# A change to a kernel

A Trainium2 kernel in raw Bass. Each change is traced through the code before it is run; then its result is given, and at the end why.

## The inputs

From the reference program:

~~~python
kernel_name = 'mk_macaron_d2_jaxref_r8_f25a0c'
~~~

The reference program's inputs, by name, type and shape:

~~~text
L0_attn_x: float32 [2, 1024, 128]
L0_attn_A_param: float32 [128]
L0_attn_B_vec: float32 [128]
L0_attn_C_vec: float32 [128]
L0_attn_D_vec: float32 [128]
L0_attn_W_proj: float32 [128, 128]
L0_attn_b_proj: float32 [128]
L0_attn_gamma: float32 [128]
L0_attn_beta: float32 [128]
L0_ffn_router_w: float32 [128, 16]
L0_ffn_router_b: float32 [16]
L0_ffn_gate_up_proj: float32 [16, 128, 256]
L0_ffn_gate_up_bias: float32 [16, 256]
L0_ffn_down_proj: float32 [16, 128, 128]
L0_ffn_down_bias: float32 [16, 128]
L1_attn_Wq: float32 [128, 128]
L1_attn_Wk: float32 [128, 128]
L1_attn_Wv: float32 [128, 128]
L1_attn_Wo: float32 [128, 128]
L1_attn_W_down_kv: float32 [128, 32]
L1_attn_W_up_k: float32 [32, 128]
L1_attn_W_up_v: float32 [32, 128]
L1_ffn_base_w: float32 [128, 128]
L1_ffn_base_b: float32 [128]
L1_ffn_gate_w: float32 [10, 128]
L1_ffn_lora_A: float32 [8, 16, 128]
L1_ffn_lora_B: float32 [8, 128, 16]
~~~

## The kernel

This version passes the check below. Parts that the changes do not touch are left out, as marked.

~~~python
import numpy as np
import concourse.bass as bass
from concourse import mybir
from contextlib import ExitStack
F32 = mybir.dt.float32
F32R = mybir.dt.float32r
ALU = mybir.AluOpType
ACT = mybir.ActivationFunctionType
AX = mybir.AxisListType
D = 128
NB, L = 2, 1024
T = NB * L
CH = 512
NC = T // CH
TPC = CH // 128
EPS = 1e-5
E0, TOP0 = 16, 4
E1, TOP1, TRUE1, RANK = 10, 2, 8, 16
LIMIT, ALPHA = 7.0, 1.702
GLU_AT_LIMIT = LIMIT / (1.0 + float(np.exp(-ALPHA * LIMIT)))
SENTINEL, TAKEN = 3.0e38, -3.0e38
LN_FFN0A, LN_SSM, LN_INNER, LN_FFN0B, LN_FFN1A, LN_ATTN, LN_FFN1B = range(7)
X_FFN0A, X_FFN0B, X_FFN1A, X_ATTN, X_FFN1B = range(5)
H, HD = 16, 8
LAT = 32
G4, HG = 4, 4
KB = L // 128
QC = L // CH
SCALE = float(np.float32(1.0) / (np.sqrt(np.float32(D)) + np.float32(1e-8)))
CLAMP = 1.0e4
DECAY = 0.01 * 0.01
VW = HD + 1
NP = 4
# ... lines 34 to 73 stand in the diff
ORDERS = {
# ... lines 75 to 87 stand in the diff
def nth(group, c):
    return group * NC + c + 1
def norm_at(n, c):
    return NORMS.index((n, c))
def nth_hi(n, c):
    return sum(m != LN_INNER for m, _ in NORMS[:norm_at(n, c) + 1])
# ... lines 94 to 100 stand in the diff
        def sb(name, shape, dt=F32):
            return ctx.enter_context(nc.sbuf_tensor(name, shape, dt))
        def sem(name):
            return ctx.enter_context(nc.semaphore(name))
        x = sb("x", [D, T])
        x_tok = sb("x_tok", [128, T // 128, D])
        xn_parts = sb("xn_parts", [D, 2, T], F32R)
        xn_hi, xn_lo = xn_parts[:, 0, :], xn_parts[:, 1, :]
        ident = sb("ident", [128, 128])
        raw_w = sb("raw_w", [128, E0 * 3 * D])
        w0_hi = sb("w0_hi", [128, E0, 3, D], F32R)
        w0_lo = sb("w0_lo", [128, E0, 3, D], F32R)
        b_gate = sb("b_gate", [128, E0])
        b_up = sb("b_up", [128, E0])
        b_up1 = sb("b_up1", [128, E0])
        early = sb("early", [128, 2, L])
        raw_s, pw = early[:, 0, :].rearrange("p (w d) -> p w d", d=D), early[:, 1, :]
        sq_hi = sb("sq_hi", [128, 8, D], F32R)
        sq_lo = sb("sq_lo", [128, 8, D], F32R)
        raw_r = sb("raw_r", [128, E0 + 16])
# ... lines 121 to 127 left out
        sel1 = sb("sel1", [2 * TRUE1, 128], F32R)
# ... lines 129 to 132 left out
        stats = sb("stats", [128, 2, TPC, 6])
# ... lines 134 to 139 left out
        logit = sb("logit", [128, 2, TPC, 20])
        logit1 = sb("logit1", [128, 2, TPC, 16])
        top8 = sb("top8", [128, 2, TPC, 8])
        taken = sb("taken", [128, 2, TPC, 20])
        shifted = sb("shifted", [128, 2, TPC, 16])
        expd = sb("expd", [128, 2, TPC, 16])
        picked = sb("picked", [128, 2, TPC, 16])
        denom = sb("denom", [128, 2, TPC])
        denom1 = sb("denom1", [128, 2, TPC])
        recip = sb("recip", [128, 2, TPC])
        share = sb("share", [128, 2, TPC, 16])
# ... lines 151 to 166 left out
        gelu = glu_s
        resid = sb("resid", [128, 2, CH])
# ... lines 169 to 172 left out
        gelu_hi, gelu_lo = gelu_parts[:, 0:2, :], gelu_parts[:, 2:4, :]
# ... lines 174 to 204 left out
        minus_c = sb("minus_c", [128, NB])
        out_t = resid
        out_recip = sb("out_recip", [128, TPC, HG])
        flat = raw_w[:, E0 * 3 * D - NP * 2 * CH:]
        gen_s, gen_pt, gen_decays = flat[:, 0:L], flat[:, L:2 * L], flat[:, 2 * L:4 * L - 128]
        gen_k = act_hi[:, 0:2, :].rearrange("p a t -> p (a t)")
        gen_q = act_hi[:, 2, 0:128]
        gen_v = tmp[:].rearrange("p a t -> p (a t)")[:, 0:KB * HG * VW].rearrange("p (k h v) -> p k h v", k=KB, h=HG)
        gen_decay = up[:].rearrange("p a t -> p (a t)")
        gen_heads = tmp[:, 1, CH - HG * HD:]
        gen_unscale, gen_recip, gen_spare = gen_small[:, 0:1], gen_small[:, 1:2], gen_small[:, 2:3]
        bank = ctx.enter_context(nc.psum_tensor("bank", [128, 8, CH], F32))
        T1, T2, LG, ST = (0, 1), 2, 5, 7
        Z, EW, OUT1 = 6, 3, 4
        G, U, S, O = 0, 1, (2, 3), 4
        SIDE_T1, SIDE_T2, SIDE = 5, 6, 7
        names = """x_loaded0 x_loaded1 x_loaded2 x_loaded3
            squares_loaded half_scaled squares_hi_ready squares_ready w_loaded0 w_loaded1 w_loaded2 w_loaded3
            small_loaded out_stored
            ident_loaded consts_ready pads_ready x_ready x_in_ready x_ssm_ready tok_in t1_ready stats_step stats_ready eps_step
# ... lines 225 to 231 stand in the diff
            z_ready z_copied ew_ready zs_ready zs_hi_ready zs_lo_ready out1_ready fin_ready out_copied
            cast_loaded prep_loaded stack0_loaded stack1_loaded stack2_loaded stack3_loaded
            kv_ready q_ready q_sq_ready q_decayed k_decayed kv_copied lat_ready lat_copied k_ready v_ready k_sq_ready
            k_hi_ready k_lo_ready v_copied q_hi_ready q_lo_ready norms_ready maxes_ready tops_ready
            tops_row bound_step bound_ready sqrt_ready minus_c_ready flag_ready neg_ready
            ao_ready ao_t_ready ao_hi_ready ao_lo_ready attn_out""".split()
        names += [f"{n}{b}" for b in range(NB) for n in
                  ("scored", "fixed", "exped", "pv_done", "ot_copied", "ot_ready",
                   "recip_ready", "normed")]
        names += """gen_staged gen_scored gen_unscaled gen_clipped gen_decayed gen_max gen_neg gen_probs
            gen_t gen_tc gen_pv gen_recip gen_out gen_table""".split()
        s = {n: sem(n) for n in names}
        block = ctx.enter_context(nc.Block())
        def chunk(c):
            return slice(c * CH, (c + 1) * CH)
        def t1_bank(n, c):
            return SIDE_T1 if n < LN_FFN1A else T1[norm_at(n, c) % 2]
        def t2_bank(n, c):
            return SIDE_T2 if n < LN_FFN1A else T2
        def logits_bank(r):
# ... lines 252 to 254 left out
        def side(engine, slot, chains, single={}):
# ... lines 256 to 258 left out
            for chain in ("in", "ssm"):
                for c in range(NC):
                    for name, step in STEPS[engine][chain].items():
                        if BASE[chain][c] + step == slot:
                            chains[chain][name](c)
        def skewed(phase, engine, ops, once={}):
            stage, order, at = STAGES[phase], ORDERS[phase][engine], ONCE.get(phase, {})
            for step in range(NC + max(stage.values())):
                for name in once:
                    if at[name] == step:
                        once[name]()
                for name in order:
                    if 0 <= step - stage[name] < NC:
                        ops[name](step - stage[name])
# ... lines 273 to 290 left out
        SMALL = [(raw_r[:, 0:E0], "router_w"), (raw_r[:, E0:E0 + E1], "gate_w"),
# ... lines 292 to 296 left out
        def _(sp):
            x_rows = io["x"].rearrange("(n p) d -> p n d", p=128)
            sp.dma_start(ident[:], io["ident"]).then_inc(s["ident_loaded"], 16)
            for c in range(NC):
# ... lines 301 to 311 left out
            def stack(g, to, part, slots, at):
                rows = slice(H * HD // G4 * g, H * HD // G4 * (g + 1))
                for slot in slots:
                    sp.dma_start(to[slot:128:SLOTS, :, at].bitcast(F32), part[rows].bitcast(F32))\
# ... lines 316 to 336 left out
            for c in range(NC):
# ... lines 338 to 340 left out
            sp.wait_ge(s["out_stored"], 16 * NC)
        @block.gpsimd
        def _(pool):
# ... lines 344 to 347 left out
            pool.memset(raw_r[:, E0 + E1:], 0.0)
            pool.memset(logit[:, :, :, E0:20], SENTINEL)
            pool.memset(logit1[:, :, :, E1:16], SENTINEL)
# ... lines 351 to 355 left out
            def norm(n, c):
# ... lines 357 to 360 left out
                pool.tensor_scalar(var_eps[:, k % 2, :], mean_var[:, k % 2, :, 1], EPS, None, ALU.add)\
# ... lines 362 to 365 left out
                pool.tensor_scalar(minus_mean[:, k % 2, :], mean_var[:, k % 2, :, 0], -1.0, None, ALU.mult)\
# ... lines 367 to 369 left out
                pool.tensor_tensor(offset[:, k % 2, :], minus_mean[:, k % 2, :], rstd[:, k % 2, :], ALU.mult)\
                    .then_inc(s["offset_ready"], 1)
            def ssm_y_z(c):
                b = c % 2
                hi = L - 1 - c * CH % L
                back = pw[:, hi - CH + 1:hi + 1][:, ::-1]
                pool.wait_ge(s["scan_ready"], c + 1)
                pool.tensor_tensor(ssm_y[:, b, :], ssm_sum[:, b * CH:(b + 1) * CH], back, ALU.mult)\
# ... lines 378 to 381 left out
                pool.tensor_tensor(ssm_z[:, b, :], xn_direct[:, b, :], ssm_y[:, b, :], ALU.add)\
                    .then_inc(s["y_ready"], 1)
            def ssm_lo(c):
# ... lines 385 to 387 left out
                pool.tensor_tensor(gelu_lo[:, c % 2, :], gelu[:, c % 2, :], gelu_hi[:, c % 2, :].bitcast(F32),
                                   ALU.subtract).then_inc(s["gelu_lo_ready"], 1)
            def ssm_out(c):
                pool.wait_ge(s["inner_scaled"], c + 1)
                pool.tensor_tensor(x[:, chunk(c)], tmp[:, c % 2, :], x[:, chunk(c)], ALU.add)\
# ... lines 393 to 410 left out
            chains = {"in": {"norm": lambda c: norm(LN_FFN0A, c)},
                      "ssm": {"norm": lambda c: norm(LN_SSM, c), "y": ssm_y_z, "gelu_lo": ssm_lo,
                              "inner_norm": lambda c: norm(LN_INNER, c), "add": ssm_out,
                              "b_norm": lambda c: norm(LN_FFN0B, c)}}
            single = {"split2_0": lambda: split_experts(2, 0), "split2_1": lambda: split_experts(2, 1),
                      "split2_2": lambda: split_experts(2, 2), "split3_0": lambda: split_experts(3, 0),
                      "split3_1": lambda: split_experts(3, 1), "split3_2": lambda: split_experts(3, 2),
                      "split_squares0": lambda: split_squares(0), "split_squares1": lambda: split_squares(1)}
# ... lines 419 to 422 left out
            skewed("ffn1a", "pool", {"norm": lambda c: norm(LN_FFN1A, c), "b_norm": lambda c: norm(LN_ATTN, c)})
# ... lines 424 to 427 left out
            skewed("ffn1b", "pool", {"norm": lambda c: norm(LN_FFN1B, c)})
        @block.scalar
        def _(eng):
            for dst, name in SMALL:
                eng.dma_start(dst, io[name]).then_inc(s["small_loaded"], 16)
            def split_small():
# ... lines 434 to 438 left out
                eng.activation(ab[:, 0:1], vecs[:, 0:1], ACT.Exp, scale=-1.0).then_inc(s["small_hi_ready"], 1)
            def split_squares():
                eng.wait_ge(s["squares_loaded"], 16)
                eng.activation(raw_s[:, 1, :], raw_s[:, 1, :], ACT.Copy, scale=0.5).then_inc(s["half_scaled"], 1)
# ... lines 443 to 449 left out
            def norm_rows(n, c):
                k = norm_at(n, c)
                b = k % 2
                tiles = (x_tok[:, TPC * c:TPC * (c + 1), :] if n == LN_FFN0A else
# ... lines 454 to 457 left out
                for t in range(TPC):
                    last = eng.activation(xt[:, b, t, :], tiles[:, t, :], ACT.Identity,
                                          bias=offset[:, b, t:t + 1], scale=rstd[:, b, t:t + 1])
# ... lines 461 to 464 left out
            def norm_hi(n, c):
# ... lines 466 to 468 left out
                if n == LN_SSM:
# ... lines 470 to 472 left out
                    eng.activation(xn_direct[:, c % 2, :], bank[:, t2_bank(n, c), :], ACT.Copy, scale=vecs[:, 3:4])
                eng.activation(dst, bank[:, t2_bank(n, c), :], ACT.Copy).then_inc(s["xn_hi_ready"], 1)
            def inner_scale(c):
                eng.wait_ge(s["t2_ready"], norm_at(LN_INNER, c) + 1)
                if c >= 2:
                    eng.wait_ge(s["x_ssm_ready"], c - 1)
                eng.activation(tmp[:, c % 2, :], bank[:, t2_bank(LN_INNER, c), :], ACT.Identity,
                               bias=vecs[:, 6:7], scale=vecs[:, 5:6]).then_inc(s["inner_scaled"], 1)
            def router_exp(r, c):
                kr = r * NC + c
                eng.wait_ge(s["shift_ready"], kr + 1)
                ne = E0 if r < 2 else E1
                eng.activation(expd[:, kr % 2, :, 0:ne], shifted[:, kr % 2, :, 0:ne], ACT.Exp)\
                   .then_inc(s["exp_ready"], 1)
            def router_out(r, c):
                kr = r * NC + c
                nr = 2 * E0 if r < 2 else 2 * TRUE1
                eng.wait_ge(s["score_psum_ready"], kr + 1)
                eng.activation(score_t[0:nr, chunk(c)], bank[0:nr, scores_bank(r), :], ACT.Copy)\
                   .then_inc(s["score_ready"], 1)
# ... lines 493 to 511 left out
            def ssm_gelu(c):
# ... lines 513 to 515 left out
                eng.activation(gelu[:, c % 2, :], ssm_z[:, c % 2, :], ACT.Gelu).then_inc(s["gelu_ready"], 1)
# ... lines 517 to 519 left out
                eng.activation(gelu_hi[:, c % 2, :], gelu[:, c % 2, :], ACT.Copy).then_inc(s["gelu_hi_ready"], 1)
            def lora_z(r, c):
                k = (r - 2) * NC + c
# ... lines 523 to 526 left out
            def lora_hi(r, c):
                k = (r - 2) * NC + c
# ... lines 529 to 537 left out
            def query_squares(c):
# ... lines 539 to 541 left out
                eng.activation(squares(c)[0], bank[:, attn_banks(c)[0], :], ACT.Square, scale=SCALE)\
                   .then_inc(s["q_sq_ready"], 1)
            def query_hi(c):
                eng.wait_ge(s["q_decayed"], 2 * c + 2)
                if c == 0:
                    eng.wait_ge(s["proj_ready"], NC)
# ... lines 548 to 555 left out
            def key_hi(c):
                if c == 0:
                    eng.wait_ge(s["y_ready"], NC)
# ... lines 559 to 636 left out
            def routed_norm(n, r):
                return {"rows": lambda c: norm_rows(n, c), "hi": lambda c: norm_hi(n, c),
                        "exp": lambda c: router_exp(r, c), "out": lambda c: router_out(r, c)}
            def lora(n, r):
                return {**routed_norm(n, r), "z_copy": lambda c: lora_z(r, c), "zs_hi": lambda c: lora_hi(r, c)}
# ... lines 642 to 646 left out
            chains = {"in": {**routed_norm(LN_FFN0A, 0), "take_in": take_in},
                      "ssm": {**routed_norm(LN_FFN0B, 1), "rows": lambda c: norm_rows(LN_SSM, c),
                              "copy": lambda c: norm_hi(LN_SSM, c), "gelu": ssm_gelu,
                              "inner_rows": lambda c: norm_rows(LN_INNER, c), "scale": inner_scale,
                              "b_rows": lambda c: norm_rows(LN_FFN0B, c)}}
# ... lines 652 to 660 left out
            skewed("ffn1a", "act", {**lora(LN_FFN1A, 2), "b_rows": lambda c: norm_rows(LN_ATTN, c),
# ... lines 662 to 664 left out
            skewed("ffn1b", "act", {**lora(LN_FFN1B, 3), "copy": out_copy})
        @block.vector
        def _(eng):
            def norm_stats(n, c):
                k = norm_at(n, c)
                b = k % 2
                if n == LN_FFN0A:
                    eng.wait_ge(s[f"x_loaded{c}"], 16)
                    if c >= 2:
                        eng.wait_ge(s["normalized"], k - 1)
                    tiles = x_tok[:, TPC * c:TPC * (c + 1), :]
                else:
                    eng.wait_ge(s["t1_ready"], nth_t1(n, c))
                    tiles = bank[:, t1_bank(n, c), :].rearrange("p (t d) -> p t d", d=D)
                for t in range(TPC):
                    last = eng.bn_stats(stats[:, b, t, :], tiles[:, t, :])
                last.then_inc(s["stats_step"], 1)
                eng.wait_ge(s["stats_step"], k + 1)
                for t in range(TPC):
                    last = eng.bn_aggr(mean_var[:, b, t, :], stats[:, b, t, :])
                last.then_inc(s["stats_ready"], 1)
            def norm_lo(n, c):
                eng.wait_ge(s["xn_hi_ready"], nth_hi(n, c))
                eng.tensor_tensor(xn_lo[:, chunk(c)], bank[:, t2_bank(n, c), :],
                                  xn_hi[:, chunk(c)].bitcast(F32), ALU.subtract).then_inc(s["xn_ready"], 1)
# ... lines 690 to 698 stand in the diff
                if moe:
                    eng.tensor_tensor(lg[:, b, :, 0:ne], by_lo, router_b[:, None, :].to_broadcast([128, TPC, E0]),
                                      ALU.add).then_inc(s["logit_half"], 1)
                else:
                    eng.tensor_copy(lg[:, b, :, 0:ne], by_lo).then_inc(s["logit_half"], 1)
                eng.wait_ge(s["logit_half"], kr + 1)
                eng.tensor_tensor(lg[:, b, :, 0:ne], lg[:, b, :, 0:ne], by_hi, ALU.add)\
                    .then_inc(s["logit_step"], 1)
                eng.wait_ge(s["logit_step"], kr + 1)
# ... lines 708 to 713 stand in the diff
                                      in_values=lg[:, b, t, :], imm_value=TAKEN)
                last.then_inc(s["taken_step"], 1)
# ... lines 716 to 742 stand in the diff
                    ins = eng.scalar_tensor_tensor(out=dst, in0=picked[:, b, :, 0:ne],
# ... lines 744 to 750 stand in the diff
                eng.wait_ge(s["small_hi_ready"], 3)
                eng.tensor_tensor(r_split[:, :, 1, :], raw_r[:].rearrange("p (r e) -> p r e", r=2),
                                  r_split[:, :, 0, :].bitcast(F32), ALU.subtract)
                eng.tensor_tensor(db_lo[:], raw_db[:], db_hi[:].bitcast(F32), ALU.subtract)
                eng.tensor_scalar(b_up1[:], b_up[:], 1.0, None, ALU.add).then_inc(s["small_ready"], 1)
            def ssm_powers():
                step = 0
                def then(ins):
                    nonlocal step
                    step += 1
                    ins.then_inc(s["prep_step"], 1)
                    eng.wait_ge(s["prep_step"], step)
                then(eng.tensor_scalar(ab[:, 1:2], ab[:, 0:1], 1.0, None, ALU.add))
                then(eng.reciprocal(ab[:, 2:3], ab[:, 1:2]))
                then(eng.tensor_tensor(ab[:, 3:4], vecs[:, 2:3], vecs[:, 1:2], ALU.mult))
                then(eng.tensor_scalar(ab[:, 4:5], vecs[:, 7:8], 0.5, None, ALU.mult))
                eng.tensor_tensor_scan(pw[:, 1:L], ab[:, 2:3].to_broadcast([128, L - 1]),
                                       zero1[:, 0:1].to_broadcast([128, L - 1]), 1.0, ALU.mult, ALU.add)\
                    .then_inc(s["ab_ready"], 1)
            def split_experts(g):
                raw = raw_w[:].rearrange("p (e w d) -> p e w d", e=E0, w=3)
                es = slice(E0 // 4 * g, E0 // 4 * (g + 1))
                eng.wait_ge(s["w0_hi_ready"], g + 1)
                eng.tensor_tensor(w0_lo[:, es], raw[:, es], w0_hi[:, es].bitcast(F32), ALU.subtract)\
                    .then_inc(s["w0_lo_ready"], 1)
            def expert(j):
                e = j % E0
                if up_on_act(j):
                    eng.wait_ge(s["up_ready"], j + 1)
                    eng.tensor_scalar(up[:, j % 2, :], up[:, j % 2, :], 1.0 - LIMIT, None, ALU.max)\
                        .then_inc(s["up_clipped"], 1)
                else:
                    eng.wait_ge(s["u_ready"], j + 1)
                    eng.tensor_scalar(up[:, j % 2, :], bank[:, U, :], b_up1[:, e:e + 1], 1.0 - LIMIT,
                                      ALU.add, ALU.max).then_inc(s["up_ready"], 1)
                eng.wait_ge(s["glu_ready"], j + 1)
                eng.wait_ge(s["s_ready"], j + 1)
                eng.scalar_tensor_tensor(out=bank[:, S[j % 2], :], in0=glu[:, j % 2, :], scalar=GLU_AT_LIMIT,
                                         in1=bank[:, S[j % 2], :], op0=ALU.min, op1=ALU.mult)\
                    .then_inc(s["glu_s_ready"], 1)
# ... lines 791 to 797 stand in the diff
                                         in1=bank[:, S[j % 2], :], op0=ALU.min, op1=ALU.mult)\
                    .then_inc(s["act_ready"], 1)
            def add_out(p):
                c = p % NC
                eng.wait_ge(s["down_done"], E0 * (p + 1))
                eng.tensor_tensor(x[:, chunk(c)], bank[:, O, :], x[:, chunk(c)], ALU.add)\
                    .then_inc(s["x_ready"], 1)
            def ssm_scan_in(c):
                n = LN_SSM
                at = c * CH % L
                b = c % 2
                eng.wait_ge(s["xn_hi_ready"], nth_hi(LN_SSM, c))
                eng.wait_ge(s["ab_ready"], 1)
                eng.scalar_tensor_tensor(out=ssm_in[:, b * CH:(b + 1) * CH], in0=bank[:, t2_bank(n, c), :],
                                         scalar=ab[:, 3:4], in1=pw[:, at:at + CH], op0=ALU.mult, op1=ALU.mult)\
                    .then_inc(s["xn_ready"], 1)
            def ssm_scan(c):
                at = c * CH % L
                b = c % 2
                eng.wait_ge(s["xn_ready"], nth_hi(LN_SSM, c))
# ... lines 818 to 820 left out
                eng.tensor_tensor_scan(ssm_sum[:, b * CH:(b + 1) * CH], ssm_in[:, b * CH:(b + 1) * CH],
                                       zero1[:, 0:1].to_broadcast([128, CH]), first, ALU.add, ALU.add)\
                    .then_inc(s["scan_ready"], 1)
            def ssm_resid(c):
                eng.wait_ge(s["proj_ready"], c + 1)
                if c >= 2:
                    eng.wait_ge(s["t1_ready"], nth_t1(LN_INNER, c - 2))
                eng.scalar_tensor_tensor(out=resid[:, c % 2, :], in0=bank[:, SIDE, :], scalar=vecs[:, 4:5],
                                         in1=xn[:, c % 2, :], op0=ALU.add, op1=ALU.add)\
                    .then_inc(s["resid_ready"], 1)
            def lora_scaled(r, c):
                k = (r - 2) * NC + c
                eng.wait_ge(s["z_copied"], k + 1)
                eng.wait_ge(s["ew_ready"], k + 1)
                if k >= 2:
                    eng.wait_ge(s["zs_lo_ready"], k - 1)
                eng.tensor_tensor(act[:, k % 2, :], glu[:, k % 2, :], bank[:, EW, :], ALU.mult)\
                    .then_inc(s["zs_ready"], 1)
            def lora_lo(r, c):
                k = (r - 2) * NC + c
                eng.wait_ge(s["zs_hi_ready"], k + 1)
                if k >= 2:
                    eng.wait_ge(s["out1_ready"], k - 1)
                eng.tensor_tensor(act_lo[:, k % 2, :], act[:, k % 2, :], act_hi[:, k % 2, :].bitcast(F32),
                                  ALU.subtract).then_inc(s["zs_lo_ready"], 1)
            def lora_out(r, c):
                k = (r - 2) * NC + c
                eng.wait_ge(s["out1_ready"], k + 1)
                eng.scalar_tensor_tensor(out=x[:, chunk(c)], in0=bank[:, OUT1, :], scalar=ab[:, 4:5],
                                         in1=x[:, chunk(c)], op0=ALU.add, op1=ALU.add)\
# ... lines 851 to 857 stand in the diff
            def query_decay(c):
                eng.wait_ge(s["q_ready"], c + 1)
                if c == 0:
                    eng.wait_ge(s["prep_loaded"], 16 * len(LATER))
                for i in range(2):
                    eng.scalar_tensor_tensor(out=q_f[:, i, :], in0=bank[:, attn_banks(c)[0], :], scalar=SCALE,
                                             in1=grow[:, 1 - i, place(c)], op0=ALU.mult, op1=ALU.mult)\
                        .then_inc(s["q_decayed"], 1)
            def query_lo(c):
                if c == 0:
                    eng.wait_ge(s["out1_ready"], NC)
                for i in range(2):
                    eng.wait_ge(s["q_hi_ready"], 2 * c + i + 1)
                    eng.tensor_tensor(q_lo[:, i, place(c)], q_f[:, i, :], q_hi[:, i, place(c)].bitcast(F32),
                                      ALU.subtract).then_inc(s["q_lo_ready"], 1)
            def key_decay(c):
                eng.wait_ge(s["k_sq_ready"], c + 1)
                for i in range(2):
                    eng.tensor_tensor(k_f[:, i, :], bank[:, attn_banks(c)[3], :], grow[:, i, place(c)], ALU.mult)\
# ... lines 877 to 883 left out
            def maxima(c):
                b = c // QC
                eng.wait_ge(s["norms_ready"], c + 1)
                for i in range(2):
                    last = eng.reduce_max(head_max[:, b, i, c % QC:c % QC + 1], bank[:, attn_banks(c)[2 * i], :],
                                          axis=AX.X)
# ... lines 890 to 908 left out
            def attn_bound(b):
                eng.wait_ge(s["maxes_ready"], QC * (b + 1))
                eng.tensor_reduce(tops[:, b, 0:2], head_max[:, b], axis=AX.X, op=ALU.max)\
                    .then_inc(s["bound_step"], 1)
                eng.wait_ge(s["bound_step"], b + 1)
                eng.tensor_tensor(tops[:, b, 2:3], tops[:, b, 0:1], tops[:, b, 1:2], ALU.mult)\
                    .then_inc(s["tops_ready"], 1)
                eng.wait_ge(s["tops_row"], b + 1)
                eng.reduce_max(bound[:, b, 0:1], bank[0:1, bound_bank(b), 0:128], axis=AX.X)\
# ... lines 918 to 922 left out
            def attn_fast(b):
# ... lines 924 to 930 left out
                def normalize(n):
                    g, qc = n // QC, n % QC
                    rows = bank[:, 6 + n % 2, :].rearrange("p (t j m) -> p t j m", t=TPC, j=HG)
                    eng.wait_ge(s[f"ot_ready{b}"], n + 1)
                    eng.reciprocal(out_recip[:], rows[:, :, :, HD]).then_inc(s[f"recip_ready{b}"], 1)
# ... lines 936 to 938 left out
                    ins = eng.tensor_tensor(place.rearrange("p t (j d) -> p t j d", j=HG), rows[:, :, :, 0:HD],
                                            out_recip[:, :, :, None].to_broadcast([128, TPC, HG, HD]), ALU.mult)
                    ins.then_inc(s[f"normed{b}"], 1)
                for u in range(UNITS):
                    g, qc, kb, hp = unit(u)
                    if kb // (CH // 128) == qc:
# ... lines 945 to 948 left out
                        eng.tensor_tensor(pair, pair, turned, ALU.mult)\
# ... lines 950 to 957 left out
            def attn_general(b):
# ... lines 959 to 961 left out
                for g in range(G4):
                    with eng.Fori(0, KB) as qb:
# ... lines 964 to 969 left out
                        for j in range(HG):
                            n = ((G4 * b + g) * KB + qb) * HG + j
                            eng.wait_ge(s["gen_scored"], n + 1)
                            eng.scalar_tensor_tensor(out=gen_s, in0=bank[:, 0:2, :].rearrange("p a q -> p (a q)"),
                                                     scalar=gen_unscale, in1=grow[:, 1, :],
                                                     op0=ALU.mult, op1=ALU.mult).then_inc(s["gen_unscaled"], 1)
# ... lines 976 to 979 left out
                            eng.tensor_tensor(gen_s, gen_s, gen_decay, ALU.mult)\
                                .then_inc(s["gen_decayed"], 1)
                            eng.wait_ge(s["gen_decayed"], n + 1)
                            eng.reduce_max(tops[:, b, 0:1], gen_s, axis=AX.X).then_inc(s["gen_max"], 1)
                            eng.wait_ge(s["gen_max"], n + 1)
                            eng.tensor_scalar(tops[:, b, 1:2], tops[:, b, 0:1], -1.0, None, ALU.mult)\
                                .then_inc(s["gen_neg"], 1)
                            eng.wait_ge(s["gen_pv"], n + 1)
                            eng.reciprocal(gen_recip, tops[:, b, 2:3]).then_inc(s["gen_recip"], 1)
                            eng.wait_ge(s["gen_recip"], n + 1)
                            eng.tensor_scalar(gen_heads[:, HD * j:HD * (j + 1)], bank[:, 4, 0:HD], gen_recip,
                                              None, ALU.mult).then_inc(s["gen_out"], 1)
# ... lines 992 to 1000 left out
            def attn_out(b):
                for c in range(QC * b, QC * (b + 1)):
                    eng.wait_ge(s["attn_out"], c + 1)
                    eng.tensor_tensor(x[:, chunk(c)], bank[:, out_bank(c), :], x[:, chunk(c)], ALU.add)\
# ... lines 1005 to 1025 left out
            chains = {"in": routed_norm(LN_FFN0A, 0),
                      "ssm": {**routed_norm(LN_FFN0B, 1), "stats": lambda c: norm_stats(LN_SSM, c),
                              "scan_in": ssm_scan_in, "scan": ssm_scan, "resid": ssm_resid,
                              "inner_stats": lambda c: norm_stats(LN_INNER, c),
                              "b_stats": lambda c: norm_stats(LN_FFN0B, c)}}
# ... lines 1031 to 1038 left out
            skewed("ffn1a", "dve", {**lora(LN_FFN1A, 2), "b_stats": lambda c: norm_stats(LN_ATTN, c),
                                    "b_lo": lambda c: norm_lo(LN_ATTN, c)},
# ... lines 1041 to 1044 left out
        def _(pe):
# ... lines 1046 to 1056 left out
            def norm_in(n, c, version):
                k = norm_at(n, c)
                if n == LN_INNER:
                    pe.wait_ge(s["resid_ready"], c + 1)
                elif n == LN_FFN0B:
# ... lines 1062 to 1064 left out
                if n < LN_FFN1A:
                    pe.wait_ge(s["x_in_ready"], NC)
                pe.wait_ge(s["normalized"], k if n < LN_FFN1A else k - 1)
                for t in range(TPC):
                    src = (resid[:, c % 2, 128 * t:128 * (t + 1)] if n == LN_INNER else
# ... lines 1070 to 1072 left out
            def norm_out(n, c):
# ... lines 1074 to 1076 left out
                if k >= 1:
                    last_n, last_c = NORMS[k - 1]
                    if last_n == LN_INNER:
# ... lines 1080 to 1085 left out
            def router_logits(r, n, c):
                kr = r * NC + c
# ... lines 1088 to 1090 left out
                if kr >= 1:
                    pe.wait_ge(s["logit_step"], kr)
                if r < 2:
                    side_free("logits", kr)
# ... lines 1095 to 1100 left out
            def router_scores(r, c):
                kr = r * NC + c
                nr = 2 * E0 if r < 2 else 2 * TRUE1
                pe.wait_ge(s["share_ready"], kr + 1)
                if kr >= 1:
                    pe.wait_ge(s["score_ready"], kr)
                if r < 2:
                    side_free("scores", kr)
                for t in range(TPC):
                    last = pe.transpose(bank[0:nr, scores_bank(r), 128 * t:128 * (t + 1)], share_hl[:, kr % 2, t, 0:nr], ident[:])
                last.then_inc(s["score_psum_ready"], 1)
            side_uses = sorted([(BASE["in"][c] + STEPS["pe"]["in"][name], c, name, c)
                                for c in range(NC) for name in ("logits", "scores")] +
                               [(BASE["ssm"][c] + STEPS["pe"]["ssm"][name], c, name, c if name == "proj" else NC + c)
                                for c in range(NC) for name in ("proj", "logits", "scores")])
            side_uses = [use[2:] for use in side_uses]
            side_read = {"logits": "logit_step", "scores": "score_ready", "proj": "resid_ready"}
            def side_free(name, i):
                at = side_uses.index((name, i))
# ... lines 1120 to 1122 left out
            def expert_in(j):
                e, c, f = j % E0, j // E0 % NC, j // E0 // NC
                at = chunk(c)
                if e == 0:
                    pe.wait_ge(s["xn_ready"], nth_hi(LN_FFN0A if f == 0 else LN_FFN0B, c))
# ... lines 1128 to 1142 left out
                if e == 0:
                    pe.wait_ge(s["score_ready"], nth(f, c))
                pe.matmul(bank[:, S[j % 2], :], sel0_all[:, e, :], score_all[:, at], start=True, stop=True)\
                  .then_inc(s["s_ready"], 1)
            def expert_down(j):
                e, c, slot = j % E0, j // E0 % NC, j % NACT
# ... lines 1149 to 1160 left out
            def ssm_proj(c):
                pe.wait_ge(s["squares_ready"], 2)
                pe.wait_ge(s["gelu_lo_ready"], c + 1)
                side_free("proj", c)
                split_matmul(bank[:, SIDE, :], sq_hi[:, 0, :], sq_lo[:, 0, :], gelu_hi[:, c % 2, :],
                             gelu_lo[:, c % 2, :], True, True).then_inc(s["proj_ready"], 1)
            def lora_front(r, c):
                k = (r - 2) * NC + c
# ... lines 1169 to 1175 left out
                pe.wait_ge(s["score_ready"], nth(r, c))
                pe.matmul(bank[:, EW, :], sel1[:], score_t[0:2 * TRUE1, at], start=True, stop=True)\
                  .then_inc(s["ew_ready"], 1)
            def lora_back(r, c):
                k = (r - 2) * NC + c
# ... lines 1181 to 1188 left out
            def routed_norm(n, r, version):
                return {"t1": lambda c: norm_in(n, c, version), "t2": lambda c: norm_out(n, c),
                        "logits": lambda c: router_logits(r, n, c), "scores": lambda c: router_scores(r, c)}
# ... lines 1192 to 1194 left out
            def keys_values(c):
                at, out = chunk(c), bank[:, attn_banks(c)[1], :]
                pe.wait_ge(s["xn_ready"], nth_hi(LN_ATTN, c))
                if c == 0:
                    pe.wait_ge(s["x_ready"], nth(X_FFN1A, NC - 1))
                elif c == 1:
                    pe.wait_ge(s["xn_ready"], nth_hi(LN_ATTN, NC - 1))
# ... lines 1202 to 1260 left out
            def attn_fast(b):
                def scores(u):
# ... lines 1263 to 1268 left out
                    for side, first, end in ((1, 0, before), (0, before, CH)):
                        for a in range(2):
                            if first < end:
                                j = 2 * hp + a
                                rows = slice(32 * j, 32 * (j + 1))
                                last = pe.matmul(bank[:, 2 * (u % 3) + a, first:end],
                                                 k_stack[g][rows, side, 128 * kb:128 * (kb + 1)],
                                                 q_stack[g][rows, side, CH * qc + first:CH * qc + end],
                                                 start=True, stop=True, tile_position=(32 * j, 0))
                    last.then_inc(s[f"scored{b}"], 1)
                def weigh(t):
                    n, i = t // KB, t % KB
                    g, _, kb, _ = unit(2 * t)
# ... lines 1282 to 1297 left out
                for t in range(steps + 2):
                    if t < steps:
                        scores(2 * t)
# ... lines 1301 to 1305 left out
                    if t < steps:
                        scores(2 * t + 1)
# ... lines 1308 to 1312 left out
            def attn_general(b):
                with pe.Fori(0, G4 * KB) as block_of_queries:
                    pe.wait_ge(s["gen_staged"], G4 * KB * b + block_of_queries + 1)
                    for j in range(HG):
                        n = (G4 * KB * b + block_of_queries) * HG + j
                        rows = slice(32 * j, 32 * (j + 1))
                        for a in range(2):
                            last = pe.matmul(bank[:, a, :], act_hi[rows, 2, 0:128], act_hi[rows, a, :],
# ... lines 1321 to 1365 left out
            chains = {"in": {**routed_norm(LN_FFN0A, 0, None), "take_in": take_in},
                      "ssm": {**routed_norm(LN_FFN0B, 1, None), "t1": lambda c: norm_in(LN_SSM, c, X_FFN0A),
                              "t2": lambda c: norm_out(LN_SSM, c), "proj": ssm_proj,
                              "inner_t1": lambda c: norm_in(LN_INNER, c, None),
                              "inner_t2": lambda c: norm_out(LN_INNER, c),
                              "b_t1": lambda c: norm_in(LN_FFN0B, c, None),
                              "b_t2": lambda c: norm_out(LN_FFN0B, c)}}
# ... lines 1373 to 1381 left out
            skewed("ffn1a", "pe", {**lora(LN_FFN1A, 2, X_FFN0B), "b_t1": lambda c: norm_in(LN_ATTN, c, X_FFN1A),
                                   "b_t2": lambda c: norm_out(LN_ATTN, c)},
# ... lines 1384 to 1394 left out
def position_tables():
    t = np.arange(L, dtype=np.float64)
    side = np.array([-1.0, 1.0])
    grow = np.exp(-DECAY * side[:, None] * (t - L // 2))
    p, q = np.arange(128)[:, None], np.arange(128)[None, :]
    row = np.arange(128)
    tables = {
        "grow": np.broadcast_to(grow[None], (128, 2, L)),
        "k_decay": grow.reshape(2, KB, 128).transpose(2, 0, 1),
        "fix": np.exp(-2 * DECAY * np.maximum(p - q, 0)),
        "decay": np.exp(-DECAY * np.abs(np.arange(128)[:, None] - (np.arange(2 * L - 128) - (L - 128))[None, :])),
# ... lines 1406 to 1408 left out
def kernel(**inputs):
# ... lines 1410 to 1416 left out
    host = {
# ... lines 1418 to 1426 left out
        "vecs": np.stack([a["L0_attn_" + n] for n in ("A_param", "B_vec", "C_vec", "D_vec", "b_proj", "gamma",
                                                      "beta")] + [a["L1_ffn_base_b"]], axis=1),
        "squares": np.stack([a["L0_attn_W_proj"].T, a["L1_ffn_base_w"].T,
                             a["L1_ffn_lora_A"].reshape(TRUE1 * RANK, D).T,
                             a["L1_ffn_lora_B"].transpose(0, 2, 1).reshape(TRUE1 * RANK, D),
                             a["L1_attn_Wq"], a["L1_attn_Wk"], a["L1_attn_Wv"], a["L1_attn_Wo"]], axis=1),
        "w_down": a["L1_attn_W_down_kv"],
        "w_up": np.stack([a["L1_attn_W_up_k"], a["L1_attn_W_up_v"]], axis=1),
# ... lines 1435 to 1438 left out
        "sel1": (np.arange(2 * TRUE1)[:, None] % TRUE1 == m128 // RANK).astype(np.float32),
# ... lines 1440 to 1450 left out
~~~

## The check

Each version is built for the chip and then run in the instruction-level simulator with its race detector on. The run must end, and the outputs must be finite and agree with the reference within bounds. A version can fail by a data race, a semaphore race, a deadlock, NaN or inf, wrong values, a read of memory that it has not written, or a refusal by the build. The simulator fills memory that was never written with NaN and refuses most reads of bytes that still belong to an earlier tile.

## Change 1, to the kernel above

~~~diff
--- before.py
+++ after.py
@@ -34,40 +34,37 @@
 SAFE_BOUND = 40.0
 WQ, WK, WV, WO = 4, 5, 6, 7
 JOBS = 2 * NC * E0
-UP_ON_ACT = 0
-BASE = {"in": (-13, -10, 2, 9), "ssm": tuple(E0 * (c + 1) + 2 for c in range(NC))}
+UP_ON_ACT = ()
+BASE = {"in": (-13, -10, 2, 9), "ssm": (18, 34, 50, 66)}
 STEPS = {
     "pe": {"in": {"take_in": 0, "t2": 4, "logits": 6, "scores": 10},
-           "ssm": {"t1": 0, "t2": 4, "proj": 10, "inner_t1": 11, "inner_t2": 15, "b_t1": 20, "b_t2": 24, "logits": 27,
-                   "scores": 34}},
+           "ssm": {"t1": 0, "t2": 4, "proj": 10, "inner_t1": 11, "inner_t2": 15, "b_t1": 20, "b_t2": 24, "logits": 27, "scores": 34}},
     "act": {"in": {"take_in": 0, "rows": 3, "hi": 5, "exp": 8, "out": 11},
-            "ssm": {"rows": 3, "copy": 5, "gelu": 8, "inner_rows": 14, "scale": 16, "b_rows": 23, "hi": 25, "exp": 31,
-                    "out": 35}},
-    "dve": {"in": {"stats": 0, "lo": 5, "pick": 6, "share": 9},
-            "ssm": {"stats": 0, "scan_in": 5, "scan": 6, "resid": 10, "inner_stats": 11, "b_stats": 20, "lo": 25,
-                    "pick": 28, "share": 32}},
+           "ssm": {"rows": 3, "copy": 5, "gelu": 8, "inner_rows": 14, "scale": 16, "b_rows": 23, "hi": 25, "exp": 31, "out": 35}},
+    "dve": {"in": {"stats": 0, "lo": 5, "pick": 6, "share": 9, "drop": 6, "total": 9},
+           "ssm": {"stats": 0, "scan_in": 5, "scan": 6, "resid": 10, "inner_stats": 11, "b_stats": 20, "lo": 25, "pick": 28, "share": 32, "drop": 28, "total": 32}},
     "pool": {"in": {"norm": 1},
-             "ssm": {"norm": 1, "y": 7, "gelu_lo": 9, "inner_norm": 12, "add": 16, "b_norm": 21}},
+           "ssm": {"norm": 1, "y": 7, "gelu_lo": 9, "inner_norm": 12, "add": 16, "b_norm": 21}},
 }
 SINGLE = {
     "pe": {},
     "act": {"split_small": -9, "split0": -6, "split1": -3, "split2": 0, "split3": 3, "split_squares": 11},
     "dve": {"split_small": -9, "split0": -6, "split1": -2, "powers": 8},
-    "pool": {"split2_0": 1, "split2_1": 2, "split2_2": 4, "split3_0": 5, "split3_1": 6, "split3_2": 8,
-             "split_squares0": 12, "split_squares1": 13},
+    "pool": {"split2_0": 1, "split2_1": 2, "split2_2": 4, "split3_0": 5, "split3_1": 6, "split3_2": 8, "split_squares0": 12, "split_squares1": 13},
 }
 FIRST_SLOT = min(BASE["in"])
-NORMS = ([(LN_FFN0A, c) for c in range(NC)] +
-         [(LN_SSM, 0), (LN_INNER, 0), (LN_SSM, 1), (LN_FFN0B, 0), (LN_INNER, 1), (LN_SSM, 2), (LN_FFN0B, 1),
-          (LN_INNER, 2), (LN_SSM, 3), (LN_FFN0B, 2), (LN_INNER, 3), (LN_FFN0B, 3)] +
+LOOP_NORMS = [(BASE["in"][c], LN_FFN0A, c) for c in range(NC)] + \
+             [(BASE["ssm"][c] + STEPS["dve"]["ssm"][name], n, c) for c in range(NC)
+              for name, n in (("stats", LN_SSM), ("inner_stats", LN_INNER), ("b_stats", LN_FFN0B))]
+NORMS = ([(n, c) for _, n, c in sorted(LOOP_NORMS)] +
          [(n, c) for n in (LN_FFN1A, LN_ATTN, LN_FFN1B) for c in range(NC)])
 STAGES = {
     "ffn1a": {"norm": 0, "t1": 0, "stats": 0, "rows": 1, "t2": 1, "hi": 2, "lo": 2, "logits": 2, "pick": 3,
-              "exp": 3, "share": 4, "scores": 4, "out": 5, "z": 5, "z_copy": 5, "zs": 5, "zs_hi": 6, "zs_lo": 6,
+              "drop": 3, "exp": 3, "total": 4, "share": 4, "scores": 4, "out": 5, "z": 5, "z_copy": 5, "zs": 5, "zs_hi": 6, "zs_lo": 6,
               "back": 6, "add": 7, "b_t1": 8, "b_stats": 8, "b_norm": 8, "b_rows": 9, "b_t2": 9, "b_hi": 10,
               "b_lo": 10},
     "ffn1b": {"norm": 0, "t1": 0, "stats": 0, "rows": 1, "t2": 1, "hi": 2, "lo": 2, "logits": 2, "pick": 3,
-              "exp": 3, "share": 4, "scores": 4, "out": 5, "z": 5, "z_copy": 5, "zs": 5, "zs_hi": 7, "zs_lo": 7,
+              "drop": 3, "exp": 3, "total": 4, "share": 4, "scores": 4, "out": 5, "z": 5, "z_copy": 5, "zs": 5, "zs_hi": 7, "zs_lo": 7,
               "back": 7, "add": 8, "turn": 9, "copy": 10},
 }
 ONCE = {"ffn1a": {"first": 11, "second": 12}}
@@ -75,13 +72,13 @@
     "ffn1a": {
         "pe": ["b_t1", "t1", "b_t2", "back", "z", "scores", "logits", "t2"],
         "act": ["b_hi", "b_rows", "zs_hi", "out", "z_copy", "hi", "rows", "exp"],
-        "dve": ["b_lo", "add", "zs_lo", "share", "pick", "lo", "zs", "b_stats", "stats"],
+        "dve": ["b_lo", "add", "zs_lo", "total", "share", "pick", "drop", "lo", "zs", "b_stats", "stats"],
         "pool": ["b_norm", "norm"],
     },
     "ffn1b": {
         "pe": ["turn", "z", "back", "scores", "t1", "logits", "t2"],
         "act": ["copy", "zs_hi", "out", "hi", "rows", "exp", "z_copy"],
-        "dve": ["add", "zs_lo", "share", "pick", "lo", "zs", "stats"],
+        "dve": ["add", "zs_lo", "total", "share", "pick", "drop", "lo", "zs", "stats"],
         "pool": ["norm"],
     },
 }
@@ -94,7 +91,7 @@
 def nth_t1(n, c):
     return norm_at(n, c) + 1 - NC
 def up_on_act(j):
-    return j < UP_ON_ACT and j % 2 == 1
+    return j in UP_ON_ACT
 def build(nc, io):
     ctx = ExitStack()
     with ctx:
@@ -225,7 +222,7 @@
             rstd_ready offset_ready normalized inner_scaled t2_ready xn_hi_ready xn_ready w0_hi_ready w0_lo_ready w0_lo_ready_late
             small_hi_ready small_ready prep_step ab_ready
             logits_ready logit_half logit_step top_step taken_step shift_ready exp_ready pick_step
-             share_ready score_psum_ready score_ready
+            share_step share_ready score_psum_ready score_ready
             g_ready u_ready s_ready glu_ready up_ready glu_s_ready up_clipped act_ready hi_ready lo_ready
             down_done
             ssm_step scan_ready y_ready gelu_ready gelu_hi_ready gelu_lo_ready proj_ready resid_ready
@@ -690,9 +687,8 @@
             def router_pick(r, c):
                 kr, b = r * NC + c, (r * NC + c) % 2
                 moe = r < 2
-                ne, sent = (E0, 8 - TOP0) if moe else (E1, 8 - TOP1)
+                ne = E0 if moe else E1
                 lg = logit if moe else logit1
-                width = ne + sent
                 eng.wait_ge(s["logits_ready"], kr + 1)
                 by_hi, by_lo = [bank[:, logits_bank(r), 0:TPC * 32].rearrange("p (t i e) -> p t i e", i=2, e=16)[:, :, i, 0:ne]
                                 for i in range(2)]
@@ -708,6 +704,12 @@
                 for t in range(TPC):
                     last = eng.max(top8[:, b, t, :], lg[:, b, t, :])
                 last.then_inc(s["top_step"], 1)
+            def router_drop(r, c):
+                kr, b = r * NC + c, (r * NC + c) % 2
+                moe = r < 2
+                ne, sent = (E0, 8 - TOP0) if moe else (E1, 8 - TOP1)
+                lg = logit if moe else logit1
+                width = ne + sent
                 eng.wait_ge(s["top_step"], kr + 1)
                 for t in range(TPC):
                     last = eng.match_replace(out=taken[:, b, t, 0:width], in_to_replace=top8[:, b, t, :],
@@ -716,27 +718,33 @@
                 eng.tensor_tensor(shifted[:, b, :, 0:ne], lg[:, b, :, 0:ne],
                                   top8[:, b, :, sent:sent + 1].to_broadcast([128, TPC, ne]), ALU.subtract)\
                     .then_inc(s["shift_ready"], 1)
+            def router_total(r, c):
+                kr, b = r * NC + c, (r * NC + c) % 2
+                moe = r < 2
+                ne = E0 if moe else TRUE1
+                step = 3 * min(kr, 2 * NC) + 4 * max(kr - 2 * NC, 0)
+                eng.wait_ge(s["exp_ready"], kr + 1)
+                eng.wait_ge(s["taken_step"], kr + 1)
+                eng.scalar_tensor_tensor(out=picked[:, b, :, 0:ne], in0=taken[:, b, :, 0:ne], scalar=TAKEN,
+                                         in1=expd[:, b, :, 0:ne], op0=ALU.is_equal, op1=ALU.mult)\
+                    .then_inc(s["pick_step"], 1)
+                eng.wait_ge(s["pick_step"], step + 1)
+                eng.tensor_reduce(denom[:, b, :], picked[:, b, :, 0:ne], axis=AX.X, op=ALU.add)\
+                    .then_inc(s["pick_step"], 1)
+                eng.wait_ge(s["pick_step"], step + 2)
+                total = denom
+                if not moe:
+                    total = denom1
+                    eng.scalar_tensor_tensor(out=denom1[:, b, :], in0=denom[:, b, :], scalar=0.0,
+                                             in1=denom[:, b, :], op0=ALU.is_equal, op1=ALU.add)\
+                        .then_inc(s["pick_step"], 1)
+                    eng.wait_ge(s["pick_step"], step + 3)
+                eng.reciprocal(recip[:, b, :], total[:, b, :]).then_inc(s["pick_step"], 1)
             def router_share(r, c):
                 kr, b = r * NC + c, (r * NC + c) % 2
                 moe = r < 2
                 ne = E0 if moe else TRUE1
-                eng.wait_ge(s["exp_ready"], kr + 1)
-                eng.wait_ge(s["taken_step"], kr + 1)
-                step = 4 * min(kr, 2 * NC) + 5 * max(kr - 2 * NC, 0)
-                def then(ins):
-                    nonlocal step
-                    step += 1
-                    ins.then_inc(s["pick_step"], 1)
-                    eng.wait_ge(s["pick_step"], step)
-                then(eng.scalar_tensor_tensor(out=picked[:, b, :, 0:ne], in0=taken[:, b, :, 0:ne], scalar=TAKEN,
-                                              in1=expd[:, b, :, 0:ne], op0=ALU.is_equal, op1=ALU.mult))
-                then(eng.tensor_reduce(denom[:, b, :], picked[:, b, :, 0:ne], axis=AX.X, op=ALU.add))
-                total = denom
-                if not moe:
-                    total = denom1
-                    then(eng.scalar_tensor_tensor(out=denom1[:, b, :], in0=denom[:, b, :], scalar=0.0,
-                                                  in1=denom[:, b, :], op0=ALU.is_equal, op1=ALU.add))
-                then(eng.reciprocal(recip[:, b, :], total[:, b, :]))
+                eng.wait_ge(s["pick_step"], 3 * min(kr + 1, 2 * NC) + 4 * max(kr + 1 - 2 * NC, 0))
                 if kr >= 2:
                     eng.wait_ge(s["score_psum_ready"], kr - 1)
                 for dst in (share[:, b, :, 0:ne], share_hl[:, b, :, 0:ne].bitcast(F32R)):
@@ -744,7 +752,8 @@
                                                    scalar=0.5 if moe else 1.0,
                                                    in1=recip[:, b, :, None].to_broadcast([128, TPC, ne]),
                                                    op0=ALU.mult, op1=ALU.mult)
-                then(ins)
+                ins.then_inc(s["share_step"], 1)
+                eng.wait_ge(s["share_step"], kr + 1)
                 eng.tensor_tensor(share_hl[:, b, :, ne:2 * ne].bitcast(F32R), share[:, b, :, 0:ne],
                                   share_hl[:, b, :, 0:ne], ALU.subtract).then_inc(s["share_ready"], 1)
             def split_small():
@@ -791,7 +800,7 @@
                 eng.wait_ge(s["glu_s_ready"], j + 1)
                 eng.wait_ge(s["up_ready"], j + 1)
                 if up_on_act(j):
-                    eng.wait_ge(s["up_clipped"], j // 2 + 1)
+                    eng.wait_ge(s["up_clipped"], UP_ON_ACT.index(j) + 1)
                 if j >= NACT:
                     eng.wait_ge(s["lo_ready"], j - NACT + 1)
                 eng.scalar_tensor_tensor(out=act[:, j % NACT, :], in0=up[:, j % 2, :], scalar=1.0 + LIMIT,
@@ -851,7 +860,8 @@
                     .then_inc(s["x_ready"], 1)
             def routed_norm(n, r):
                 return {"stats": lambda c: norm_stats(n, c), "lo": lambda c: norm_lo(n, c),
-                        "pick": lambda c: router_pick(r, c), "share": lambda c: router_share(r, c)}
+                        "pick": lambda c: router_pick(r, c), "drop": lambda c: router_drop(r, c),
+                        "total": lambda c: router_total(r, c), "share": lambda c: router_share(r, c)}
             def lora(n, r):
                 return {**routed_norm(n, r), "zs": lambda c: lora_scaled(r, c), "zs_lo": lambda c: lora_lo(r, c),
                         "add": lambda c: lora_out(r, c)}
~~~

### Trace

1. The diff, hunk by hunk.
   - Schedule constants: `UP_ON_ACT` becomes `()`, `BASE["ssm"]` becomes `(18, 34, 50, 66)`, and `STEPS["dve"]` gains `"drop"` and `"total"` in both chains. `NORMS` is computed by sorting `LOOP_NORMS`, and `STAGES` gains `drop` 3 and `total` 4.
   - `ORDERS`: the two `dve` lists gain `total` before `share` and `drop` after `pick`.
   - `up_on_act` tests membership.
   - Semaphore names: `share_step` is added.
   - `router_pick` is cut after the `eng.max` loop. The rest becomes `router_drop`, touching `taken`, `shifted`, `taken_step` and `shift_ready`.
   - `router_share` is cut. Its front becomes `router_total`, touching `picked`, `denom`, `denom1`, `recip` and `pick_step`. The rest keeps the two share writes, with `share_step` in place of the last `pick_step` increment.
   - The activation path uses `UP_ON_ACT.index(j) + 1`.
   - The vector `routed_norm` maps the two new names.

2. `BASE["ssm"]`. The old value is `E0 * (c + 1) + 2` with `E0 = 16`: 18, 34, 50, 66. The new literal is the same. The `pe`, `act` and `pool` step tables keep their numbers and their key order.

3. Does the computed `NORMS` reorder the norm chain, which indexes many semaphores? The "in" entries sit at -13, -10, 2, 9, all below 18. The ssm entries: stats at 18, 34, 50, 66; inner at 29, 45, 61, 77; b at 38, 54, 70, 86. Sorted, this reads SSM0, INNER0, SSM1, FFN0B0, INNER1, SSM2, FFN0B1, INNER2, SSM3, FFN0B2, INNER3, FFN0B3. That is the old literal list item by item. All keys are distinct, so no tie decides anything.

4. `up_on_act`. Before, `j < 0` was false for every job; now `j in ()` is also false for every job. The branches waiting on `up_clipped` are never taken, and `.index` is never called. Uses inside left-out lines cannot be judged.

5. `router_pick` and `router_drop`. `ne` keeps its value in pick, and `sent` and `width` move to drop, where they are used. In the step table `"pick": 6` precedes `"drop": 6`, and at 28 the order is the same. For c = 0 of the "in" chain both fall in slot -13 + 6 = -7, pick first. Drop waits `top_step >= kr + 1`, which pick has just issued on its own queue. In the skewed phases both have stage 3 and the lists put `pick` before `drop`. The cut leaves the same instruction sequence.

6. The count of `pick_step`. The old total was 4 per MoE router pass and 5 per later one. One increment, after the share writes, moved to `share_step`, so 3 and 4 remain. In `router_total`, `step = 3 * min(kr, 8) + 4 * max(kr - 8, 0)`: kr = 0 gives 0, kr = 7 gives 21, kr = 8 gives 24, kr = 15 gives 24 + 28 = 52. A MoE pass issues multiply, reduce and reciprocal: 3. A later pass issues the extra `denom1` step: 4. In `router_share` the wait is on `3 * min(kr + 1, 8) + 4 * max(kr + 1 - 8, 0)`: kr = 0 gives 3, kr = 8 gives 28, kr = 15 gives 56. Each equals the count after that pass's total, so the numbers are consistent as long as total is issued first.

7. `share_step`. It is declared in `names`, rises once per pass on the second of the two share writes, and is waited at `kr + 1`. This keeps the form of the old `then(ins)`, in which only the last write was counted. The following subtraction reads `share` and `share_hl`. The Vector engine's completion counting for the first write stands as before, and the count of passes agrees.

8. Is total issued before share in the skewed phases? Both have stage 4, and `skewed` walks `ORDERS`: `["b_lo", "add", "zs_lo", "total", "share", ...]` and `["add", "zs_lo", "total", "share", ...]`. Total precedes share there.

9. Is total issued before share in the slot-driven phase? That order comes from `side`, whose printed loop is `for name, step in STEPS[engine][chain].items():` with `if BASE[chain][c] + step == slot: chains[chain][name](c)`. The order within a slot is therefore the insertion order of the step table. The new table for "in" is `{"stats": 0, "lo": 5, "pick": 6, "share": 9, "drop": 6, "total": 9}`. Both `share` and `total` have step 9, and `share` is the earlier key. The `ssm` table shows the same: `"share": 32, "drop": 28, "total": 32`.

10. First trip by hand. `FIRST_SLOT` is -13. For c = 0 the "in" base is -13.
   - Slot -7: pick(0), drop(0). `shift_ready` reaches 1, so ScalarE can run the exp of kr = 0 at its step 8, raising `exp_ready` to 1.
   - Slot -4: the loop meets `share` first and emits `router_share(0, 0)`. Its first instruction is `eng.wait_ge(s["pick_step"], 3 * min(1, 8) + 4 * max(1 - 8, 0))`, that is, `pick_step >= 3`.
   - Only after the whole share body, later in the same slot, does the loop emit `router_total(0, 0)`, which makes `pick_step` 1, 2, 3.

   At the wait `pick_step` is 0, since no earlier total has been emitted: c = 0 is the first "in" pass, and c = 1 has its step 9 at slot -1.

11. Could anything else raise `pick_step` to 3? The printed increments are the ones in `router_total`, all on the vector queue. The count formula starts at 0 for kr = 0 and admits no other increments. The Trainium skill's architecture page says each engine has its own instruction stream and program counter, synchronizing through semaphores; its PSUM page calls the VectorE queue strict FIFO. The wait and the increments share one stream, with the wait ahead, so the reciprocal that would satisfy it lies behind it.

12. Consequence on other engines. `share_ready` stays 0, so PE stops at `pe.wait_ge(s["share_ready"], kr + 1)` in `router_scores(0, 0)`, and `score_ready` stays 0. The expert jobs with `e == 0` wait on `score_ready`. The output store cannot complete. No stale `recip` is read, because the wait precedes the read; so wrong values or NaN are not met first.

13. A middle and a last trip confirm the pattern: for ssm c = 1, base 34, slot 66 emits share(5) wanting `pick_step >= 18` before total(5) brings it from 15 to 18. The last, c = 3, has the same inversion at slot 98. These are never reached.

14. Weighing. The constants and the norm order agree with the old ones, and the new semaphore counts are consistent with each other. The decisive place is the key order of `STEPS["dve"]`, which puts the consumer `share` ahead of its producer `total` in one in-order queue. It is certain on every schedule and is met at the first router pass. The forecast is a deadlock on the vector queue at `pick_step >= 3`.

Verdict before the run: it deadlocks (chance of passing: 3 in 100).

### Result

The version deadlocked.

~~~text
DeadlockException: Deadlock detected!
simulate(): machine quiescent with 21 timeline(s) still parked — deadlock:
  core 0 I-212: parked on SemWait { wait: SyncWait { sync_type: semaphore, id: 159, ant_name: Some("hi_ready"), wait_mode: sem_ge_imm, wait_value: Some(1), wait_reg: None }, receive_overhead_ns: 35 }
  core 0 I-3043: parked on SemWait { wait: SyncWait { sync_type: semaphore, id: 146, ant_name: Some("pick_step"), wait_mode: sem_ge_imm, wait_value: Some(3), wait_reg: None }, receive_overhead_ns: 7 }
  core 0 I-6540: parked on SemWait { wait: SyncWait { sync_type: semaphore, id: 148, ant_name: Some("share_ready"), wait_mode: sem_ge_imm, wait_value: Some(1), wait_reg: None }, receive_overhead_ns: 12 }
[cut]
~~~

## Trying a fix

Steps 9 and 10 found this fault: I-3043 is parked on `pick_step` at 3, the wait that opens `router_share(0, 0)`, and I-6540 on `share_ready` at 1 is step 12's consequence. A repair must put `total` ahead of `share` in both chains of `STEPS["dve"]`, as `ORDERS` already does.

~~~diff
--- before.py
+++ after.py
@@ -42,6 +42,6 @@
     "act": {"in": {"take_in": 0, "rows": 3, "hi": 5, "exp": 8, "out": 11},
            "ssm": {"rows": 3, "copy": 5, "gelu": 8, "inner_rows": 14, "scale": 16, "b_rows": 23, "hi": 25, "exp": 31, "out": 35}},
-    "dve": {"in": {"stats": 0, "lo": 5, "pick": 6, "share": 9, "drop": 6, "total": 9},
-           "ssm": {"stats": 0, "scan_in": 5, "scan": 6, "resid": 10, "inner_stats": 11, "b_stats": 20, "lo": 25, "pick": 28, "share": 32, "drop": 28, "total": 32}},
+    "dve": {"in": {"stats": 0, "lo": 5, "pick": 6, "drop": 6, "total": 9, "share": 9},
+           "ssm": {"stats": 0, "scan_in": 5, "scan": 6, "resid": 10, "inner_stats": 11, "b_stats": 20, "lo": 25, "pick": 28, "drop": 28, "total": 32, "share": 32}},
     "pool": {"in": {"norm": 1},
            "ssm": {"norm": 1, "y": 7, "gelu_lo": 9, "inner_norm": 12, "add": 16, "b_norm": 21}},
~~~

With `total` keyed before `share`, each slot issues the three `pick_step` increments before the wait on them, and the vector queue has the old instruction order within each chain. Per-pass counts of 3 and 4 match both formulas. The remaining risk is a fault the deadlock hid: the final `pick_step` wait now stands in `router_share`, and left-out lines may use the changed names. Both seem unlikely. Chance of passing: 93 in 100.

The patched version passed the check.

The pass confirms that the key order in the two `dve` tables was the fault, and it shows no second one. The patch cures it and gives up no part of the change. The two lines were tested only together; before the patch the `ssm` table carried the same slip at step 32. Both `ORDERS` lists already have `total` first, so no other printed place needs mending. The patched version was not run on a chip.

## Why change 1 failed

The rule that decides is the code's: a wait placed before its only increments on one engine's stream is never met. In the slot-driven phase that placing comes from dict order in `side`. Before the change both halves stood in one `router_share`, so the producer came first whatever the table's order. The Trainium skill's PSUM page says the VectorE queue is strict FIFO, so a chip would hang too (not run).

The trace in hindsight. The trace's forecast of a deadlock was right, and steps 9 to 11 decided it. The counts hold when recounted: `pick_step` stands at 24 after eight passes and 56 after sixteen, and ssm c = 1 wants 18 at slot 66. Step 12's stop of PE in `router_scores` matches the message. The pass of the patched version bears out steps 3 and 6: the computed `NORMS` and the new counts needed no repair. Step 4's remark about uses in left-out lines stays open, though the patched version passes with `UP_ON_ACT` as the change left it.

To carry over. When one routine is cut into two and the schedule emits same-slot steps in table order, check that the producing half's key precedes the consuming half's in every table, not just in the phase lists.
